# A change to a kernel

A Trainium2 kernel in raw Bass. Each change is traced through the code before it is run; then its result is given, and at the end why.

## The inputs

From the reference program:

~~~python
kernel_name = 'mk_vit_tower_postln_d2_tok_img768_r4_a0de96'
~~~

The reference program's inputs, by name, type and shape:

~~~text
x: float32 [64, 3, 96, 96]
L0_tok_ln_weight: float32 [3840]
L0_tok_ln_bias: float32 [3840]
L0_tok_proj_weight: float32 [192, 3840]
L0_tok_proj_bias: float32 [192]
L0_attn_dw_w: float32 [192, 1, 9]
L0_attn_pw_w: float32 [12, 16, 16]
L0_attn_pw_b: float32 [192]
L0_attn_ak_w: float32 [12, 9, 16]
L0_attn_ak_b: float32 [108]
L0_attn_pt_w: float32 [192, 192]
L0_attn_pt_b: float32 [192]
L0_ffn_gate_w: float32 [8, 192]
L0_ffn_w1: float32 [8, 512, 192]
L0_ffn_w2: float32 [8, 192, 512]
L0_ffn_w3: float32 [8, 512, 192]
L0_ffn_ws1: float32 [512, 192]
L0_ffn_ws2: float32 [192, 512]
L0_ffn_ws3: float32 [512, 192]
L1_attn_w_qkv: float32 [2304, 192]
L1_attn_w_out: float32 [192, 768]
L1_attn_b_out: float32 [192]
L1_attn_scale: float32 [12]
L1_ffn_ln_gamma: float32 [192]
L1_ffn_ln_beta: float32 [192]
L1_ffn_router_w: float32 [192, 8]
L1_ffn_w1: float32 [8, 192, 768]
L1_ffn_w2: float32 [8, 768, 192]
~~~

## The kernel

This version passes the check below. Parts that the changes do not touch are left out, as marked.

~~~python
import numpy as np
from contextlib import ExitStack
import concourse.bass as bass
# ... lines 4 to 9 stand in the diff
AX = mybir.AxisListType.X
P = 128
B, C, IMG, PATCH = 64, 3, 96, 16
GRID = IMG // PATCH
L = GRID * GRID
T = B * L
NT = T // P
D = 192
DB = D - P
WS = 256.0
SHIFTS = 5
PD = PATCH * PATCH * SHIFTS * C
CLASSES = ((5, 294), (5, 294), (4, 168), (3, 12), (1, 192))
KR = sum(n for _, n in CLASSES)
KC, NK = 120, KR // 120
EPS = 1e-5
H, K, IPG = 12, 9, 16
PAD = (K - 1) // 2
NTP = NT + 2 * PAD
HT = NT // 2
HTP = HT + 2 * PAD
HA = P // IPG
E = 8
HID0, HID1 = 512, 768
H1, DH = 12, 64
# ... lines 35 to 43 stand in the diff
ROW = D + 2
AHEAD = 2
class Chain:
    def __init__(self, eng, sem):
        self.eng, self.sem, self.n = eng, sem, 0
    def link(self, ins):
        self.n += 1
        ins.then_inc(self.sem, 1)
        self.eng.wait_ge(self.sem, self.n)
def rows(ap, n):
    return ap.rearrange("(a n) -> a n", a=1).to_broadcast([n, ap.shape[0]])
def five(nc, out, xh, xl, ah, al, b):
    nc.tensor.matmul(out, xh[:, 0], ah, start=True, stop=False)
    nc.tensor.matmul(out, xl[:, 0], ah, start=False, stop=False)
    nc.tensor.matmul(out, xh[:, 0], al, start=False, stop=False)
    nc.tensor.matmul(out, xh[:, 1], b, start=False, stop=False)
    return nc.tensor.matmul(out, xl[0:DB, 1], b[0:DB], start=False, stop=True)
def five_t(nc, out, ah, al, b, xh, xl):
    nc.tensor.matmul(out, ah, xh[:, 0], start=True, stop=False)
    nc.tensor.matmul(out, ah, xl[:, 0], start=False, stop=False)
    nc.tensor.matmul(out, al, xh[:, 0], start=False, stop=False)
    nc.tensor.matmul(out, b, xh[:, 1], start=False, stop=False)
    return nc.tensor.matmul(out, b[0:DB], xl[0:DB, 1], start=False, stop=True)
# ... lines 67 to 80 left out
def pipelined(eng, n, r, *stages):
    lead = max(a for a, _ in stages)
    def peeled(i):
        for a, f in stages:
            if 0 <= i + a < n:
                f(i + a, (i + a) % r, (i + a) // r)
    for i in range(-lead, 0):
        peeled(i)
    with eng.Fori(0, (n - lead) // r) as q:
        for u in range(r):
            for a, f in stages:
                f(r * q + u + a, (u + a) % r, q + (u + a) // r)
    for i in range((n - lead) // r * r, n):
        peeled(i)
def scope(nc, ctx, tag):
    sb = lambda n, s, d=F32: ctx.enter_context(nc.sbuf_tensor(tag + n, s, d))
    ps = lambda n, s, d=F32: ctx.enter_context(nc.psum_tensor(tag + n, s, d))
    def sem(n):
        SPENT.append(nc.alloc_semaphore(tag + n))
        return SPENT[-1]
    return sb, ps, sem
def patch_projection(nc, dr, h, ident):
    ctx = ExitStack()
    with ctx:
        sb, pst, sem = scope(nc, ctx, "pp_")
        x = [sb(f"x{u}", [P, KR]) for u in range(2)]
        xh, xl = sb("xh", [KC, 2, NK, P], F16), sb("xl", [KC, 2, NK, P], F16)
# ... lines 108 to 115 left out
        colsum, bias = sb("colsum", [P, D]), sb("bias", [P, D])
# ... lines 117 to 123 left out
        w_in, small_in = sem("w_in"), sem("small_in")
        x_in = [sem(f"x_in{u}") for u in range(2)]
        link = sem("link")
        ones_set, wsum_done, sums_done, centred, w_hi, w_ready = (
            sem(n) for n in ("ones_set", "wsum_done", "sums_done", "centred", "w_hi", "w_ready"))
        x_transposed, x_counted, hi_done, lo_done, xs_free, mm_done, acc_free = (
            sem(n) for n in ("x_transposed", "x_counted", "hi_done", "lo_done", "xs_free", "mm_done", "acc_free"))
        var_done, std_done = sem("var_done"), sem("std_done")
        block = ctx.enter_context(nc.Block())
        @block.sync
        def _(sp):
            sp.dma_start(wl[:], dr["tok_w"]).then_inc(w_in, 16)
            for u in range(2):
                sp.dma_start(x[u][:], dr["x"][u]).then_inc(x_in[u], 16)
            def load(t, u, i):
                sp.wait_ge(x_transposed, t + 1)
                sp.wait_ge(x_counted, t + 1)
                sp.dma_start(x[u][:], dr["x"][t + 2]).then_inc(x_in[u], 16)
# ... lines 142 to 146 left out
        def _(act):
            act.sem_inc(acc_free, AHEAD)
            for dst, name in ((lnw, "tok_lnw"), (lnb, "tok_lnb"), (negmult, "tok_negmult")):
                act.dma_start(dst[:], dr[name]).then_inc(small_in, 16)
            act.dma_start(pbias[:], dr["tok_b"].rearrange("(a n) -> a n", a=1)).then_inc(small_in, 16)
            act.dma_start(cw[:], rows(dr["tok_class"], P)).then_inc(small_in, 16)
            act.wait_ge(centred, 1)
            nc.scalar.activation(wh[:], wsum[:], ACT.Copy, scale=WS).then_inc(w_hi, 1)
            def split_hi(t, u, i):
                act.wait_ge(x_transposed, t + 1)
                act.wait_ge(mm_done, t + 1)
                nc.scalar.activation(xh[:, u], xt[u][:].rearrange("p (k q) -> p k q", k=NK), ACT.Copy).then_inc(hi_done, 1)
            def evacuate(t, u, i):
                act.wait_ge(mm_done, t + 1 + AHEAD)
                nc.scalar.activation(h[:, t, 0:D], acc[u][:, 0:D], ACT.Copy, scale=1.0 / WS).then_inc(acc_free, 1)
            skewed(act, NT, split_hi, evacuate)
            act.wait_ge(var_done, 1)
            nc.scalar.activation(rstd[:], rstd[:], ACT.Sqrt).then_inc(std_done, 1)
        @block.vector
        def _(dve):
            ch = Chain(dve, link)
            dve.sem_inc(lo_done, AHEAD)
            dve.wait_ge(w_in, 16)
            dve.wait_ge(small_in, 80)
# ... lines 171 to 186 left out
            ins.then_inc(centred, 1)
            dve.wait_ge(w_hi, 1)
            nc.vector.scalar_tensor_tensor(wlo[:], wsum[:], WS, wh[:], ALU.mult, ALU.subtract).then_inc(w_ready, 1)
            def count(t, u, i):
                dve.wait_ge(x_in[u], 16 * (i + 1))
                at = 0
# ... lines 193 to 198 left out
                nc.vector.tensor_tensor(xl[:, u], xt[u][:].rearrange("p (k q) -> p k q", k=NK), xh[:, u],
                                        ALU.subtract).then_inc(lo_done, 1)
            pairs(dve, NT, count)
            dve.wait_ge(lo_done, NT + AHEAD)
# ... lines 203 to 206 left out
            nc.vector.tensor_scalar(rstd[:], mv[:, :, 1], EPS, None, ALU.add).then_inc(var_done, 1)
            dve.wait_ge(std_done, 1)
            dve.wait_ge(acc_free, NT + AHEAD)
# ... lines 210 to 213 left out
        def _(pe):
            pe.sem_inc(mm_done, AHEAD)
# ... lines 216 to 222 left out
            def transpose(t, u, i):
                pe.wait_ge(x_in[u], 16 * (i + 1))
                pe.wait_ge(lo_done, t + 1)
                for k in range(NK):
                    ins = nc.tensor.transpose(xt[u][:, k * P:(k + 1) * P], x[u][:, k * KC:(k + 1) * KC], ident[:])
                ins.then_inc(x_transposed, 1)
            def project(t, u, i):
                pe.wait_ge(lo_done, t + 1 + AHEAD)
# ... lines 231 to 237 left out
def normalise(nc, z, h, xh, xl, ident16, tag, affine=None):
    ctx = ExitStack()
    with ctx:
        sb, pst, sem = scope(nc, ctx, tag)
# ... lines 242 to 245 left out
        link, var_done, std_done, h_done, hi_done, lo_done, t_done, t_used, gb_in = (
            sem(n) for n in ("link", "var_done", "std_done", "h_done", "hi_done", "lo_done", "t_done", "t_used", "gb_in"))
# ... lines 248 to 296 left out
            def transpose(t, u, i):
                pe.wait_ge(t_used, t + 1)
                for n, s in enumerate((sh, sh, sl, sl)):
                    ins = nc.tensor.transpose(ts[u][:, n, :], s[:, t, (n % 2) * P:(n % 2 + 1) * P], ident16[:])
                ins.then_inc(t_done, 1)
            pairs(pe, NT, transpose)
def dynamic_convolution(nc, dr, h, xh, xl):
    ctx = ExitStack()
    with ctx:
        sb, pst, sem = scope(nc, ctx, "dc_")
# ... lines 307 to 314 left out
        mx, rs = sb("mx", [P, NT * H]), sb("rs", [P, NT * H])
# ... lines 316 to 319 left out
        pv = [pst(f"pv{u}", [P, 512]) for u in range(2)]
        w_in, bias_in, w_hi, w_ready, link, plink = (sem(n) for n in ("w_in", "bias_in", "w_hi", "w_ready", "link", "plink"))
        x_ready, edges, conv_done, pw_done, ca_done, c_hi, c_lo = (
            sem(n) for n in ("x_ready", "edges", "conv_done", "pw_done", "ca_done", "c_hi", "c_lo"))
        k_done, k_out, v_done, v_out, centred, exp_done, halo, prod_done, prod_used = (
# ... lines 325 to 382 left out
        def _(dve):
# ... lines 384 to 389 left out
            def values(t, u, i):
                dve.wait_ge(v_done, t + 1)
                nc.vector.scalar_tensor_tensor(v[:, PAD + t, :], pv[u][:, 0:D], 1.0 / WS, ptb[:], ALU.mult, ALU.add).then_inc(v_out, 1)
# ... lines 393 to 425 left out
        def _(pe):
            pe.wait_ge(w_ready, 1)
            def values(t, u, i):
                pe.wait_ge(v_out, t + 1)
                five(nc, pv[u][:, 0:D], xh[:, :, t, :], xl[:, :, t, :], wh[:, O_PT:O_PT + D], wl[:, O_PT:O_PT + D],
                     wh[:, O_PT + D:]).then_inc(v_done, 1)
# ... lines 432 to 451 left out
def experts(nc, dr, x, h, xh, xl, idents, slots, sums, tag, hid, gated, shared):
    ident, tri, ones16 = idents
# ... lines 454 to 462 left out
    with ctx:
        sb, pst, sem = scope(nc, ctx, tag)
# ... lines 465 to 484 left out
        ph = [[pst(f"ph{u}{k}", [P, 512]) for k in range(2)] for u in range(2)]
        px = pst("px", [P, 512])
        pt = pst("pt", [P, nm * P])
        py = pst("py", [P, 512])
        w_in = [sem(f"w_in{u}") for u in range(2)]
        (w_split, w_hi, r_in, r_hi, r_ready, l_done, l_out, link, centred, exp_done, both_done, rank_done, consts_in) = (
            sem(n) for n in ("w_split", "w_hi", "r_in", "r_hi", "r_ready", "l_done", "l_out", "link", "centred", "exp_done",
                             "both_done", "rank_done", "consts_in"))
        fill_set, filled, rows_copied, rows_marked, routed, scattered, sums_in, y_seen = (
            sem(n) for n in ("fill_set", "filled", "rows_copied", "rows_marked", "routed", "scattered", "sums_in", "y_seen"))
        h_done, g_done, t_done, y_done = (sem(n) for n in ("h_done", "g_done", "t_done", "y_done"))
# ... lines 496 to 500 left out
        def _(sp):
# ... lines 502 to 513 left out
            def load(n, u, q):
                at = bass.ds(n * P, P)
# ... lines 516 to 549 left out
        def _(act):
# ... lines 551 to 567 left out
            def rows_hi(n, u, q):
                act.wait_ge(xt_done, n + 1)
                act.wait_ge(h_done, NS + n + 1)
                nc.scalar.activation(xsh[:, u % 2], px[:, 0:2 * P].rearrange("p (c q) -> p c q", c=2), ACT.Copy).then_inc(xh_done, 1)
            def silu_of(base):
                def silu(n, u, q):
                    v = u % 2
                    act.wait_ge(h_done, base + n + 1 + AHEAD)
                    if gated:
                        act.wait_ge(g_done, base + n + 1)
                        nc.scalar.activation(act_out[v][:], ph[v][0][:, 0:hid], ACT.Silu, scale=1.0 / WS).then_inc(silu_done, 1)
                    else:
                        act.wait_ge(t_done, base + n + 1)
                        nc.scalar.activation(g[v][:, 0:wcol], ph[v][0][:, 0:wcol], ACT.Silu, scale=1.0 / WS)
                        nc.scalar.activation(g[v][:, wcol:], ph[v][1][:, 0:wcol], ACT.Silu, scale=1.0 / WS).then_inc(g_done, 1)
                return silu
            def hidden_hi_of(base):
                def hidden_hi(n, u, q):
                    act.wait_ge(t_done, base + n + 1 + AHEAD)
                    act.wait_ge(y_done, base + n + 1)
                    nc.scalar.activation(gh[:, u % 2], pt[:].rearrange("p (m q) -> p m q", m=nm), ACT.Copy).then_inc(gh_done, 1)
# ... lines 589 to 593 left out
        def _(dve):
            ch = Chain(dve, link)
            dve.sem_inc(g_done, AHEAD)
            dve.sem_inc(l_out, AHEAD)
            for one in (y_out, gl_done, xl_done):
                dve.sem_inc(one, 1)
# ... lines 600 to 604 left out
            def logits(t, u, i):
                dve.wait_ge(l_done, t + 1)
                nc.vector.tensor_scalar(lg[:, t, :], ph[u][0][:, 0:E], 1.0 / WS, None, ALU.mult).then_inc(l_out, 1)
            def split_weights(v, i):
                e_ = E * shared if type(i) is int and v + 2 * i == 0 else v + 2 * i - shared
                dve.wait_ge(w_hi, v + 2 * i + 1)
# ... lines 611 to 613 left out
                nc.vector.scalar_tensor_tensor(w[:, e_, O_2L:COLS], st[:, 2 * nw:], WS, w[:, e_, O_2H:O_2L], ALU.mult, ALU.subtract).then_inc(w_split, 1)
# ... lines 615 to 618 left out
            dve.wait_ge(l_out, NT + AHEAD)
            over = lambda a, n: a.rearrange("p (n a) -> p n a", a=1).to_broadcast([a.shape[0], a.shape[1], n])
# ... lines 621 to 623 left out
            TT(lg[:], lg[:], over(m[:], E), ALU.subtract).then_inc(centred, 1)
            dve.wait_ge(exp_done, 1)
# ... lines 626 to 638 left out
            TT(both[:].rearrange("p e t -> p t e"), sel1[:], sel2[:], ALU.add).then_inc(both_done, 1)
# ... lines 640 to 672 left out
            def rows_lo(n, u, q):
                dve.wait_ge(xh_done, n + 1)
                dve.wait_ge(h_done, NS + n + 1)
                TT(xsl[:, u % 2], px[:, 0:2 * P].rearrange("p (c q) -> p c q", c=2), xsh[:, u % 2], ALU.subtract).then_inc(xl_done, 1)
            def gate_of(base):
                def gate(n, u, q):
                    v = u % 2
                    if gated:
                        dve.wait_ge(silu_done, base + n + 1)
                        dve.wait_ge(t_done, base + n + 1)
                        nc.vector.scalar_tensor_tensor(g[v][:], ph[v][1][:, 0:hid], 1.0 / WS, act_out[v][:], ALU.mult, ALU.mult).then_inc(g_done, 1)
                return gate
            def hidden_lo_of(base):
                def hidden_lo(n, u, q):
                    dve.wait_ge(gh_done, base + n + 1)
                    TT(gl[:, u % 2], pt[:].rearrange("p (m q) -> p m q", m=nm), gh[:, u % 2], ALU.subtract).then_inc(gl_done, 1)
                return hidden_lo
            def add_shared(n, u, q):
                dve.wait_ge(y_done, n + 1 + AHEAD)
                nc.vector.scalar_tensor_tensor(h[:, n, :], py[:, 0:D], 1.0 / WS, h[:, n, :], ALU.mult, ALU.add).then_inc(y_out, 1)
            def share(n, u, q):
                dve.wait_ge(y_done, NS + n + 1 + AHEAD)
# ... lines 695 to 702 left out
        def _(pe):
            for two in (h_done, t_done, y_done):
                pe.sem_inc(two, AHEAD)
            pe.wait_ge(r_ready, 1)
            def logits(t, u, i):
                pe.wait_ge(l_out, t + 1)
                five(nc, ph[u][0][:, 0:E], xh[:, :, t, :], xl[:, :, t, :], rh[:, 0, :], rl[:, 0, :], rh[:, 1, :]).then_inc(l_done, 1)
# ... lines 710 to 713 left out
            nc.tensor.matmul(ph[0][1][:, 0:E * NT], ones16[:], cols, start=True, stop=True).then_inc(rank_done, 1)
# ... lines 715 to 741 left out
            def turn_of(base):
                def turn(n, u, q):
                    v = u % 2
                    pe.wait_ge(g_done, base + n + 1 + AHEAD)
                    pe.wait_ge(gl_done, base + n + 1)
                    for k in range(nm):
                        ins = nc.tensor.transpose(pt[:, k * P:(k + 1) * P], g[v][:, k * P:(k + 1) * P], ident[:])
                    ins.then_inc(t_done, 1)
                return turn
            def rows_in(n, u, q):
                pe.wait_ge(x_in[u], 32 * (q + 1))
                pe.wait_ge(xl_done, n + 1)
                nc.tensor.transpose(px[:, 0:P], xb[u][:, 0:P], ident[:])
                nc.tensor.transpose(px[:, P:2 * P], xb[u][:, P:2 * P], ident[:]).then_inc(xt_done, 1)
            if shared:
                pe.wait_ge(w_split, 1)
                own = lambda n: E
                pipelined(pe, NS, 4, (2, first_of(0, lambda n, v: (xh[:, :, n, :], xl[:, :, n, :]), own)), (1, turn_of(0)), (0, second_of(0, own)))
            pe.wait_ge(w_split, ne)
            by_block = lambda n: pe.value_load(eb[0:1, bass.ds(n, 1)], min_val=0, max_val=E - 1)
            pipelined(pe, NB, R, (3, rows_in), (2, first_of(NS, sorted_rows, by_block)), (1, turn_of(NS)), (0, second_of(NS, by_block)))
def attention_weights(nc, dr, h, w, small):
    wqh, wql, wqb, woh, wol = w
    mask, isc, fold = small
    ctx = ExitStack()
# ... lines 767 to 779 stand in the diff
            sp.dma_start(wost[:], dr["at_wout"]).then_inc(w_in, 16)
        @block.scalar
        def _(act):
            act.wait_ge(w_in, 32)
            nc.scalar.activation(wqh[:], wst[:, 0], ACT.Copy, scale=WS)
            nc.scalar.activation(wqb[:], wst[:, 1], ACT.Copy, scale=WS)
            nc.scalar.activation(woh[:], wost[:], ACT.Copy, scale=WS).then_inc(w_hi, 1)
# ... lines 787 to 793 stand in the diff
            nc.vector.scalar_tensor_tensor(wol[:], wost[:], WS, woh[:], ALU.mult, ALU.subtract)
        @block.gpsimd
        def _(pool):
            pool.wait_ge(small_in, 64)
            nc.gpsimd.tensor_tensor(h[:], h[:], bout[:].rearrange("p (a n) -> p a n", a=1).to_broadcast([P, NT, D]), ALU.add)
def attention(nc, dr, h, xh, xl, ident):
# ... lines 800 to 1046 stand in the diff
        def _(pool):
            nc.gpsimd.memset(ident[:], 0.0).then_inc(const_set, 1)
            nc.gpsimd.memset(ident16[:], 0.0).then_inc(const_set, 1)
            nc.gpsimd.memset(ones16[:], 1.0).then_inc(const_set, 1)
            pool.wait_ge(const_set, 3)
            for m in (ident, ident16):
                nc.gpsimd.affine_select(out=m[:], in_=m[:], compare_op=ALU.not_equal, fill=1.0, base=0,
                                        pattern=[[-1, P]], channel_multiplier=1)
            nc.gpsimd.affine_select(out=tri[:], in_=ones16[:], compare_op=ALU.is_gt, fill=0.0, base=0,
                                    pattern=[[1, P]], channel_multiplier=-1)
def recycle_semaphores(nc):
    nc.clear_and_free_semaphores(SPENT)
    SPENT.clear()
    nc.all_engine_barrier()
def build(nc, dr, out, stage):
    SPENT.clear()
    with (nc.sbuf_tensor("h", [P, NT, D], F32) as h, nc.sbuf_tensor("ident", [P, P], F32) as ident,
          nc.sbuf_tensor("ident16", [P, P], F16) as ident16, ExitStack() as stack):
        tri = stack.enter_context(nc.sbuf_tensor("tri", [P, P], F16))
        ones16 = stack.enter_context(nc.sbuf_tensor("ones16", [P, P], F16))
        constants(nc, ident, ident16, tri, ones16)
        slots = nc.dram_tensor("slots", [NB * P, ROW], F32, kind="Internal").ap()
        sums = nc.dram_tensor("sums", [2 * T + RING * P, D], F32, kind="Internal").ap()
        xh = stack.enter_context(nc.sbuf_tensor("xh", [P, 2, NT, P], F16))
        xl = stack.enter_context(nc.sbuf_tensor("xl", [P, 2, NT, P], F16))
# ... lines 1072 to 1109 left out
def lay_out(inp):
# ... lines 1111 to 1132 left out
    pw, ak, pt = f["L0_attn_pw_w"], f["L0_attn_ak_w"], f["L0_attn_pt_w"].T
    w = np.zeros((P, 2 * P + 2 * HA * K + 2 * D), np.float32)
    heads_b = list(range(HA, H)) * 2
    for n in range(HA):
        r = slice(n * IPG, (n + 1) * IPG)
        for g, head in ((0, n), (1, heads_b[n])):
            w[r, g * P + n * IPG:g * P + (n + 1) * IPG] = pw[head].T
            w[r, 2 * P + (g * HA + n) * K:2 * P + (g * HA + n + 1) * K] = ak[head].T
    w[:, 2 * P + 2 * HA * K:2 * P + 2 * HA * K + D] = pt[:P]
    w[:, 2 * P + 2 * HA * K + D:] = np.concatenate([pt[P:], pt[P:]])
    d["dc_w"] = w
    wq = f["L1_attn_w_qkv"].T
    d["at_wqkv"] = np.stack([wq[:P], twice(wq)], 1)
    d["at_wout"] = f["L1_attn_w_out"].T.reshape(NM, P, D).transpose(1, 0, 2).reshape(P, NM * D)
    d["at_bout"] = f["L1_attn_b_out"]
# ... lines 1148 to 1154 stand in the diff
        return np.stack([r[:P], twice(r)], 1)
    def pack(first, second):
        return np.concatenate([first[:P], twice(first), second.reshape(-1, P, D).transpose(1, 0, 2).reshape(P, -1)], 1)
    d["f0_router"] = router(f["L0_ffn_gate_w"].T)
    d["f0_w"] = np.stack([pack(np.concatenate([a.T, c.T], 1), b.T) for a, b, c in
                          [(f["L0_ffn_w1"][e], f["L0_ffn_w2"][e], f["L0_ffn_w3"][e]) for e in range(E)]
                          + [(f["L0_ffn_ws1"], f["L0_ffn_ws2"], f["L0_ffn_ws3"])]])
    d["f1_router"] = router(f["L1_ffn_router_w"])
    d["f1_w"] = np.stack([pack(f["L1_ffn_w1"][e], f["L1_ffn_w2"][e]) for e in range(E)])
    return {k: np.ascontiguousarray(v) for k, v in d.items()}
STAGE = 9
def kernel(**inputs):
    import concourse.bacc as bacc
    from concourse.bass_utils import run_bass_kernel_spmd as run
    d = lay_out(inputs)
    nc = bacc.Bacc("TRN2", target_bir_lowering=False, num_devices=1)
    dr = {k: nc.dram_tensor("in_" + k, v.shape, mybir.dt.from_np(v.dtype), kind="ExternalInput").ap() for k, v in d.items()}
# ... lines 1172 to 1175 left out
~~~

## The check

Each version is built for the chip and then run in the instruction-level simulator with its race detector on. The run must end, and the outputs must be finite and agree with the reference within bounds. A version can fail by a data race, a semaphore race, a deadlock, NaN or inf, wrong values, a read of memory that it has not written, or a refusal by the build. The simulator fills memory that was never written with NaN and refuses most reads of bytes that still belong to an earlier tile.

## Change 1, to the kernel above

~~~diff
--- before.py
+++ after.py
@@ -4,6 +4,7 @@
 from concourse import mybir
 F32 = mybir.dt.float32
 F16 = mybir.dt.float16
+BF16 = mybir.dt.bfloat16
 I32 = mybir.dt.int32
 ALU = mybir.AluOpType
 ACT = mybir.ActivationFunctionType
@@ -35,9 +36,8 @@
 INNER = H1 * DH
 NM = INNER // P
 PAIR = 2 * L
-PG = 32
-NPG = P // PG
-GP = PG // 4
+PAIRS = B // 2
+GP = 4
 NEG = -1e30
 NB = 2 * T // P + E - 1
 RING = 6
@@ -767,13 +767,13 @@
     with ctx:
         sb, pst, sem = scope(nc, ctx, "aw_")
         wst, wost = sb("wst", [P, 2, 3 * INNER]), sb("wost", [P, NM * D])
-        bout = sb("bout", [P, D])
-        w_in, small_in, w_hi, link = (sem(n) for n in ("w_in", "small_in", "w_hi", "link"))
+        bout, mst = sb("bout", [P, D]), sb("mst", [2, (1 + H1 // 2) * PAIR])
+        w_in, small_in, w_hi, isc_inv = (sem(n) for n in ("w_in", "small_in", "w_hi", "isc_inv"))
         block = ctx.enter_context(nc.Block())
         @block.sync
         def _(sp):
             sp.dma_start(bout[:], rows(dr["at_bout"], P)).then_inc(small_in, 16)
-            sp.dma_start(mask[:], dr["at_mask"]).then_inc(small_in, 16)
+            sp.dma_start(mst[:], dr["at_mask"]).then_inc(small_in, 16)
             sp.dma_start(isc[:], dr["at_scale"]).then_inc(small_in, 16)
             sp.dma_start(fold[:], dr["at_fold"]).then_inc(small_in, 16)
             sp.dma_start(wst[:], dr["at_wqkv"]).then_inc(w_in, 16)
@@ -787,7 +787,10 @@
         @block.vector
         def _(dve):
             dve.wait_ge(small_in, 64)
-            nc.vector.reciprocal(isc[:], isc[:])
+            nc.vector.tensor_copy(mask[:], mst[:])
+            nc.vector.reciprocal(isc[:], isc[:]).then_inc(isc_inv, 1)
+            dve.wait_ge(isc_inv, 1)
+            nc.vector.tensor_scalar(isc[:], isc[:], 1.0 / WS, None, ALU.mult)
             dve.wait_ge(w_hi, 1)
             nc.vector.scalar_tensor_tensor(wql[:], wst[:, 0], WS, wqh[:], ALU.mult, ALU.subtract)
             nc.vector.scalar_tensor_tensor(wqb[DB:P], wst[DB:P, 1], WS, wqb[DB:P], ALU.mult, ALU.subtract)
@@ -800,247 +803,234 @@
     ctx = ExitStack()
     with ctx:
         sb, pst, sem = scope(nc, ctx, "at_")
-        GT = PG * NT
-        HG = GT // 2
+        GT = GP * PAIR
         NH = H1 // 2
         W6 = NH * PAIR
+        HALF = INNER // 2
         wqh, wql, wqb = (sb(n, [P, 3 * INNER], F16) for n in ("wqh", "wql", "wqb"))
         woh, wol = sb("woh", [P, NM * D], F16), sb("wol", [P, NM * D], F16)
-        mask, isc, fold = sb("mask", [PAIR, PAIR]), sb("isc", [P, NM]), sb("fold", [P, P])
+        mask, isc, fold = sb("mask", [2, PAIR + W6], BF16), sb("isc", [P, NM]), sb("fold", [P, P])
         attention_weights(nc, dr, h, (wqh, wql, wqb, woh, wol), (mask, isc, fold))
         oh, ol = sb("oh", [P, NM, NT, P], F16), sb("ol", [P, NM, NT, P], F16)
-        xgh, xgl = sb("xgh", [P, 2, GT], F16), sb("xgl", [P, 2, GT], F16)
-        qk = sb("qk", [P, 2 * NM, GT])
-        qkh, qkl = sb("qkh", [P, 2 * NM, GT], F16), sb("qkl", [P, 2 * NM, GT], F16)
+        xgh, xgl = sb("xgh", [P, 2, T], F16), sb("xgl", [P, 2, T], F16)
+        qk = [sb(f"qk{u}", [P, 2 * NM, GT]) for u in range(2)]
+        ss = [sb(f"ss{u}", [P, 2, GT]) for u in range(2)]
+        sq = [sb(f"sq{u}", [P, GT]) for u in range(2)]
         eps = sb("eps", [P, 1])
-        sq = [sb(f"sq{u}", [P, HG]) for u in range(2)]
-        ss = sb("ss", [P, 2, 2, HG])
+        qs = [sb(f"qs{u}", [P, 2 * NM, PAIR]) for u in range(2)]
+        qsh, qsl = sb("qsh", [P, 2, 2 * NM, PAIR], F16), sb("qsl", [P, 2, 2 * NM, PAIR], F16)
         vh, vl = sb("vh", [PAIR, 2, INNER], F16), sb("vl", [PAIR, 2, INNER], F16)
         sm = [sb(f"sm{u}", [PAIR, 2, W6]) for u in range(2)]
         mx, rs = [[sb(f"{n}{u}", [PAIR, H1]) for u in range(2)] for n in ("mx", "rs")]
-        ph, pl = sb("ph", [PAIR, 2, W6], F16), sb("pl", [PAIR, 2, W6], F16)
-        pss = [pst(f"pss{u}", [P, 512]) for u in range(2)]
-        pv = [pst(f"pv{u}", [P, 512]) for u in range(2)]
-        pt = [pst(f"pt{u}", [P, 512]) for u in range(2)]
-        po = [pst(f"po{u}", [P, 512]) for u in range(2)]
-        (p_done, p_out, sq_done, sq_used, ss_done, fold_done, root_done, rn_done, scaled, qk_hi, qk_lo) = (sem(n) for n in (
-            "p_done", "p_out", "sq_done", "sq_used", "ss_done", "fold_done", "root_done", "rn_done", "scaled", "qk_hi", "qk_lo"))
-        (v_done, v_hi, v_lo, s_done, s_out, mx_done, centred, exp_done, rs_done, prob_done, t_done, t_hi, t_lo, o_done, o_hi, o_lo, rs_inv, rn_ready) = (
-            sem(n) for n in ("v_done", "v_hi", "v_lo", "s_done", "s_out", "mx_done", "centred", "exp_done", "rs_done", "prob_done",
-                             "t_done", "t_hi", "t_lo", "o_done", "o_hi", "o_lo", "rs_inv", "rn_ready"))
-        eps_set, grouped = sem("eps_set"), sem("grouped")
-        NP = 4 * NM
+        ph, pl = sb("ph", [PAIR, 2, 2, W6], F16), sb("pl", [PAIR, 2, 2, W6], F16)
+        pq = pst("pq", [P, 512])
+        pss = pst("pss", [P, 2, 512])
+        pv = pst("pv", [P, 2, 512])
+        pt = pst("pt", [P, 2, 512])
+        po = pst("po", [P, 512])
+        pq_done, pq_out, sq_done, sq_used, root_done, rn_done, rn_ready = (sem(n) for n in (
+            "pq_done", "pq_out", "sq_done", "sq_used", "root_done", "rn_done", "rn_ready"))
+        USES = 2 * NM + 2
+        qk_lo, s_done, t_done, o_done = (sem(n) for n in ("qk_lo", "s_done", "t_done", "o_done"))
+        centred, v_lo, t_lo, o_lo = (sem(n) for n in ("centred", "v_lo", "t_lo", "o_lo"))
+        scaled, qk_hi, mx_done, exp_done, rs_done, rs_inv, prob_done, v_done, v_hi, t_hi, o_hi = (sem(n) for n in (
+            "scaled", "qk_hi", "mx_done", "exp_done", "rs_done", "rs_inv", "prob_done", "v_done", "v_hi", "t_hi", "o_hi"))
+        eps_set, grouped, p_done, p_out = (sem(n) for n in ("eps_set", "grouped", "p_done", "p_out"))
         block = ctx.enter_context(nc.Block())
-        tiles = lambda x, c, lo, n, p, np_: x[:, c, lo:lo + n, bass.ds(p, np_)]
         head = lambda hd: ((hd % 2) * DH, hd // 2)
+        heads = lambda a: a.rearrange("p a (m n) -> p (a m) n", n=PAIR)
+        over = lambda a: a[:].rearrange("p (n a) -> p n a", a=1).to_broadcast([PAIR, H1, PAIR])
+        def use_of(u, place):
+            k = 5 * (u % GP) + place
+            return {12: 12, 14: 13}.get(k) if k >= 2 * NM else k
         @block.tensor
         def _(pe):
-            with pe.Fori(0, NPG) as g:
-                for n in range(NP):
-                    m, hf = n // 2, n % 2
-                    pe.wait_ge(p_out, g * NP + n + 1)
-                    c = slice(m * P, (m + 1) * P)
-                    if n == 0:
-                        pe.wait_ge(grouped, g + 1)
-                    xs = [x[:, :, hf * HG:(hf + 1) * HG] for x in (xgh, xgl)]
-                    five_t(nc, pv[n % 2][:, 0:HG], wqh[:, c], wql[:, c], wqb[:, c], *xs).then_inc(p_done, 1)
-                for n in range(4):
-                    pe.wait_ge(ss_done, g * 4 + n + 1)
-                    pe.wait_ge(root_done, g * 4 + n + 1)
-                    nc.tensor.matmul(pt[n % 2][:, 0:HG], fold[:], ss[:, n // 2, n % 2, :], start=True, stop=True).then_inc(fold_done, 1)
-                pe.wait_ge(qk_lo, g * 2 * NM + 2 * NM + 1)
-                def scores(j):
-                    pe.wait_ge(v_lo, g * GP + j + 1)
-                    for half in range(2):
-                        ins = None
-                        xs = [x[:, :, j * PAIR:(j + 1) * PAIR] for x in (xgh, xgl)]
-                        c = slice(2 * INNER + half * (INNER // 2), 2 * INNER + (half + 1) * (INNER // 2))
-                        ins = five(nc, pv[half][0:PAIR, 0:INNER // 2], *xs, wqh[:, c], wql[:, c], wqb[:, c])
-                    ins.then_inc(v_done, 1)
-                    pe.wait_ge(s_out, g * GP + j + 1)
-                    for hd in range(H1):
-                        o, m = head(hd)
-                        out = pss[hd % 2][0:PAIR, m * PAIR:(m + 1) * PAIR]
-                        part = lambda t, mm: t[o:o + DH, mm, j * PAIR:(j + 1) * PAIR]
-                        for k, (a, b) in enumerate(((qkh, qkh), (qkl, qkh), (qkh, qkl))):
-                            ins = nc.tensor.matmul(out, part(a, m), part(b, NM + m), start=(k == 0), stop=(k == 2))
-                    ins.then_inc(s_done, 1)
-                def mix(j):
-                    pe.wait_ge(prob_done, g * GP + j + 1)
-                    pe.wait_ge(t_lo, g * GP + j + 1)
-                    for hd in range(H1):
-                        ins = nc.tensor.transpose(pt[hd % 2][0:PAIR, hd // 2 * PAIR:(hd // 2 + 1) * PAIR],
-                                                  sm[j % 2][:, hd % 2, hd // 2 * PAIR:(hd // 2 + 1) * PAIR], ident[0:PAIR, 0:PAIR])
-                    ins.then_inc(t_done, 1)
-                    pe.wait_ge(t_lo, g * GP + j + 2)
-                    pe.wait_ge(o_lo, g * GP + j + 1)
-                    for hd in range(H1):
-                        o, m = head(hd)
-                        out = po[0][o:o + DH, m * PAIR:(m + 1) * PAIR]
-                        for k, (a, b) in enumerate(((vh, ph), (vl, ph), (vh, pl))):
-                            ins = nc.tensor.matmul(out, a[:, j % 2, hd * DH:(hd + 1) * DH], b[:, hd % 2, m * PAIR:(m + 1) * PAIR],
-                                                   start=(k == 0), stop=(k == 2))
-                    ins.then_inc(o_done, 1)
-                scores(0)
-                for j in range(GP):
-                    if j + 1 < GP:
-                        scores(j + 1)
-                    mix(j)
-            pe.wait_ge(o_hi, NPG * GP)
-            pe.wait_ge(o_lo, NPG * GP + 1)
+            pe.wait_ge(grouped, 1)
+            def ahead(place):
+                def step(n, u, q):
+                    k, g, v = use_of(u, place), 2 * q + u // GP, u // GP
+                    if k is None:
+                        return
+                    pe.wait_ge(pq_out, g * USES + k + 1)
+                    if k < 2 * NM:
+                        c = slice(k * P, (k + 1) * P)
+                        xs = [x[:, :, bass.ds(g * GT, GT)] for x in (xgh, xgl)]
+                        five_t(nc, pq[:, 0:GT], wqh[:, c], wql[:, c], wqb[:, c], *xs).then_inc(pq_done, 1)
+                    else:
+                        i = k - 2 * NM
+                        pe.wait_ge(sq_used, g * 2 * NM + (i + 1) * NM + AHEAD)
+                        nc.tensor.matmul(pq[:, 0:GT], fold[:], ss[v][:, i, :], start=True, stop=True).then_inc(pq_done, 1)
+                return (7, step)
+            def scores(n, u, q):
+                v = u % 2
+                pe.wait_ge(qk_lo, n + 1 + AHEAD)
+                pe.wait_ge(centred, n + 1)
+                for par in range(2):
+                    nc.tensor.matmul(pss[0:PAIR, par, 0:W6], mask[:, 0:PAIR], mask[:, PAIR:], start=True, stop=False)
+                for hd in range(H1):
+                    o, m = head(hd)
+                    for k, (a, b) in enumerate(((qsh, qsh), (qsl, qsh), (qsh, qsl))):
+                        ins = nc.tensor.matmul(pss[0:PAIR, hd % 2, m * PAIR:(m + 1) * PAIR], a[o:o + DH, v, m, :], b[o:o + DH, v, NM + m, :],
+                                               start=False, stop=(k == 2 and hd >= H1 - 2))
+                ins.then_inc(s_done, 1)
+            def values(n, u, q):
+                pe.wait_ge(v_lo, n + 1)
+                xs = [x[:, :, bass.ds(n * PAIR, PAIR)] for x in (xgh, xgl)]
+                for half in range(2):
+                    c = slice(2 * INNER + half * HALF, 2 * INNER + (half + 1) * HALF)
+                    ins = five(nc, pv[0:PAIR, half, 0:HALF], *xs, wqh[:, c], wql[:, c], wqb[:, c])
+                ins.then_inc(v_done, 1)
+            def turn(n, u, q):
+                pe.wait_ge(prob_done, n + 1)
+                pe.wait_ge(t_lo, n + 1)
+                for hd in range(H1):
+                    c = slice(hd // 2 * PAIR, (hd // 2 + 1) * PAIR)
+                    ins = nc.tensor.transpose(pt[0:PAIR, hd % 2, c], sm[u % 2][:, hd % 2, c], ident[0:PAIR, 0:PAIR])
+                ins.then_inc(t_done, 1)
+            def mix(n, u, q):
+                v = u % 2
+                pe.wait_ge(t_lo, n + 2)
+                pe.wait_ge(v_lo, n + 2)
+                pe.wait_ge(o_lo, n + 1)
+                for hd in range(H1):
+                    o, m = head(hd)
+                    for k, (a, b) in enumerate(((vh, ph), (vl, ph), (vh, pl))):
+                        ins = nc.tensor.matmul(po[o:o + DH, m * PAIR:(m + 1) * PAIR], a[:, v, hd * DH:(hd + 1) * DH],
+                                               b[:, v, hd % 2, m * PAIR:(m + 1) * PAIR], start=(k == 0), stop=(k == 2))
+                ins.then_inc(o_done, 1)
+            pipelined(pe, PAIRS, 2 * GP, ahead(0), (2, scores), ahead(1), (1, values), ahead(2), (1, turn), ahead(3), (0, mix), ahead(4))
+            pe.wait_ge(o_hi, PAIRS)
+            pe.wait_ge(o_lo, PAIRS + 1)
             def project(t, u, i):
-                pe.wait_ge(p_out, NPG * NP + t + 1)
+                pe.wait_ge(p_out, t + 1)
                 for k, (a, b) in enumerate(((oh, woh), (ol, woh), (oh, wol))):
                     for m in range(NM):
-                        ins = nc.tensor.matmul(pv[u][:, 0:D], a[:, m, t, :], b[:, m * D:(m + 1) * D], start=(k == m == 0), stop=(k == 2 and m == NM - 1))
+                        ins = nc.tensor.matmul(pv[:, u, 0:D], a[:, m, t, :], b[:, m * D:(m + 1) * D], start=(k == m == 0), stop=(k == 2 and m == NM - 1))
                 ins.then_inc(p_done, 1)
             pairs(pe, NT, project)
         @block.scalar
         def _(act):
-            act.sem_inc(p_out, AHEAD)
-            act.sem_inc(root_done, AHEAD)
-            with act.Fori(0, NPG) as g:
-                for n in range(NP):
-                    m, hf = n // 2, n % 2
-                    act.wait_ge(p_done, g * NP + n + 1)
-                    act.wait_ge(sq_used, g * NP + n + 1)
-                    if n == 0:
-                        act.wait_ge(qk_lo, g * 2 * NM + 1)
-                        act.wait_ge(scaled, g * 2 * NM + 1)
-                    to = ss[:, m // NM, hf, :] if m % NM == 0 else sq[n % 2][:]
-                    nc.scalar.activation(to, pv[n % 2][:, 0:HG], ACT.Square, scale=1.0 / WS).then_inc(sq_done, 1)
-                    nc.scalar.activation(qk[:, m, hf * HG:(hf + 1) * HG], pv[n % 2][:, 0:HG], ACT.Copy, scale=1.0 / WS).then_inc(p_out, 1)
-                for n in range(4):
-                    act.wait_ge(fold_done, g * 4 + n + 1)
-                    nc.scalar.activation(ss[:, n // 2, n % 2, :], pt[n % 2][:, 0:HG], ACT.Sqrt).then_inc(root_done, 1)
-                act.wait_ge(root_done, g * 4 + 4 + AHEAD)
-                act.wait_ge(eps_set, 1)
-                nc.scalar.activation(ss[:], ss[:], ACT.Sqrt, bias=eps[:]).then_inc(rn_done, 1)
-                for m in range(2 * NM):
-                    act.wait_ge(scaled, g * 2 * NM + m + 2)
-                    if m == 0:
-                        act.wait_ge(s_done, g * GP + 1)
-                    nc.scalar.activation(qkh[:, m, :], qk[:, m, :], ACT.Copy).then_inc(qk_hi, 1)
-                def values(j):
-                    n = g * GP + j
-                    act.wait_ge(v_done, n + 2)
-                    act.wait_ge(o_done, n + 1)
-                    for half in range(2):
-                        ins = nc.scalar.activation(vh[:, j % 2, half * (INNER // 2):(half + 1) * (INNER // 2)], pv[half][0:PAIR, 0:INNER // 2], ACT.Copy, scale=1.0 / WS)
-                    ins.then_inc(v_hi, 1)
-                def probabilities(j):
-                    n = g * GP + j
-                    act.wait_ge(centred, n + 1)
-                    nc.scalar.activation(sm[j % 2][:], sm[j % 2][:], ACT.Exp).then_inc(exp_done, 1)
-                def transposed(j):
-                    n = g * GP + j
-                    act.wait_ge(t_done, n + 1 + AHEAD)
-                    act.wait_ge(o_done, n + AHEAD)
-                    for par in range(2):
-                        ins = nc.scalar.activation(ph[:, par, :], pt[par][0:PAIR, 0:W6], ACT.Copy)
-                    ins.then_inc(t_hi, 1)
-                    act.wait_ge(o_done, n + 1 + AHEAD)
-                    nc.scalar.activation(oh[:, :, :, bass.ds(g * PG + 4 * j, 4)], po[0][:, 0:W6].rearrange("p (m t q) -> p m t q", m=NM, q=4), ACT.Copy).then_inc(o_hi, 1)
-                values(0)
-                probabilities(0)
-                for j in range(GP):
-                    if j + 1 < GP:
-                        values(j + 1)
-                        probabilities(j + 1)
-                    transposed(j)
+            act.sem_inc(pq_out, 1)
+            def ahead(place):
+                def step(n, u, q):
+                    k, g, v = use_of(u, place), 2 * q + u // GP, u // GP
+                    if k is None:
+                        return
+                    act.wait_ge(pq_done, g * USES + k + 1)
+                    if k < 2 * NM:
+                        act.wait_ge(sq_used, g * 2 * NM + k + 1)
+                        to = ss[v][:, k // NM, :] if k % NM == 0 else sq[k % 2][:]
+                        nc.scalar.activation(to, pq[:, 0:GT], ACT.Square, scale=1.0 / WS).then_inc(sq_done, 1)
+                        nc.scalar.activation(qk[v][:, k, :], pq[:, 0:GT], ACT.Copy, scale=isc[:, k:k + 1] if k < NM else 1.0 / WS).then_inc(pq_out, 1)
+                    else:
+                        nc.scalar.activation(ss[v][:, k - 2 * NM, :], pq[:, 0:GT], ACT.Copy).then_inc(pq_out, 1)
+                return (7, step)
+            def roots(n, u, q):
+                if u % GP == GP - 1:
+                    g, v = 2 * q + u // GP, u // GP
+                    act.wait_ge(pq_out, (g + 1) * USES + 1)
+                    nc.scalar.activation(ss[v][:], ss[v][:], ACT.Sqrt).then_inc(root_done, 1)
+                    act.wait_ge(root_done, g + 1)
+                    nc.scalar.activation(ss[v][:], ss[v][:], ACT.Sqrt, bias=eps[:]).then_inc(rn_done, 1)
+            def scaled_hi(n, u, q):
+                act.wait_ge(scaled, n + 1)
+                act.wait_ge(s_done, n + 1)
+                nc.scalar.activation(qsh[:, u % 2], qs[u % 2][:], ACT.Copy).then_inc(qk_hi, 1)
+            def values_hi(n, u, q):
+                act.wait_ge(v_done, n + 1)
+                act.wait_ge(o_done, n + 1)
+                nc.scalar.activation(vh[:, u % 2].rearrange("p (a n) -> p a n", a=2), pv[0:PAIR, :, 0:HALF], ACT.Copy, scale=1.0 / WS).then_inc(v_hi, 1)
+            def exponentials(n, u, q):
+                act.wait_ge(centred, n + 2)
+                nc.scalar.activation(sm[u % 2][:], sm[u % 2][:], ACT.Exp).then_inc(exp_done, 1)
+            def turned_hi(n, u, q):
+                act.wait_ge(t_done, n + 1 + AHEAD)
+                act.wait_ge(o_done, n + 1)
+                nc.scalar.activation(ph[:, u % 2], pt[0:PAIR, :, 0:W6], ACT.Copy).then_inc(t_hi, 1)
+            def mixed_hi(n, u, q):
+                act.wait_ge(o_done, n + 1 + AHEAD)
+                nc.scalar.activation(oh[:, :, :, bass.ds(n * 4, 4)], po[:, 0:W6].rearrange("p (m t q) -> p m t q", m=NM, q=4), ACT.Copy).then_inc(o_hi, 1)
+            act.wait_ge(eps_set, 1)
+            pipelined(act, PAIRS, 2 * GP, ahead(0), (3, scaled_hi), ahead(1), (1, values_hi), (2, exponentials), ahead(2),
+                      (1, turned_hi), (7, roots), ahead(3), (0, mixed_hi), ahead(4))
         @block.vector
         def _(dve):
+            dve.sem_inc(p_out, AHEAD)
+            for one in (centred, v_lo, t_lo, o_lo):
+                dve.sem_inc(one, 1)
             nc.vector.memset(eps[:], 1e-8).then_inc(eps_set, 1)
-            with dve.Fori(0, NPG) as g:
-                dve.wait_ge(v_done, g * GP + 1)
-                for a, b in ((xgh, xh), (xgl, xl)):
-                    for c in range(2):
-                        ins = nc.vector.tensor_copy(a[:, c, :].rearrange("f (j t q) -> f j t q", t=NT, q=4),
-                                                    b[:, c, :, bass.ds(g * PG, PG)].rearrange("f t (j q) -> f j t q", q=4))
-                ins.then_inc(grouped, 1)
-                dve.wait_ge(rn_done, g + 1)
-                nc.vector.reciprocal(ss[:], ss[:]).then_inc(rn_ready, 1)
-                dve.wait_ge(rn_ready, g + 1)
-                for m in range(2 * NM):
-                    w = qk[:, m, :].rearrange("p (a n) -> p a n", a=2)
-                    if m < NM:
-                        ins = nc.vector.scalar_tensor_tensor(w, w, isc[:, m:m + 1], ss[:, 0], ALU.mult, ALU.mult)
-                    else:
-                        ins = nc.vector.tensor_tensor(w, w, ss[:, 1], ALU.mult)
-                    ins.then_inc(scaled, 1)
-                def scores(j):
-                    n = g * GP + j
-                    s = sm[j % 2]
-                    dve.wait_ge(v_hi, n + 1)
-                    for half in range(2):
-                        c = slice(half * (INNER // 2), (half + 1) * (INNER // 2))
-                        ins = nc.vector.scalar_tensor_tensor(vl[:, j % 2, c], pv[half][0:PAIR, 0:INNER // 2], 1.0 / WS, vh[:, j % 2, c], ALU.mult, ALU.subtract)
-                    ins.then_inc(v_lo, 1)
-                    dve.wait_ge(s_done, n + 2)
-                    dve.wait_ge(t_done, n + 1)
-                    mk = mask[:].rearrange("p (a n) -> p a n", a=1).to_broadcast([PAIR, NH, PAIR])
-                    for par in range(2):
-                        ins = nc.vector.tensor_tensor(s[:, par, :].rearrange("p (m n) -> p m n", m=NH), pss[par][0:PAIR, 0:W6].rearrange("p (m n) -> p m n", m=NH), mk, ALU.add)
-                    ins.then_inc(s_out, 1)
-                    dve.wait_ge(s_out, n + 2)
-                    nc.vector.tensor_reduce(mx[j % 2][:], s[:].rearrange("p a (m n) -> p (a m) n", n=PAIR), AX, ALU.max).then_inc(mx_done, 1)
-                    dve.wait_ge(mx_done, n + 1)
-                    s3 = s[:].rearrange("p a (m n) -> p (a m) n", n=PAIR)
-                    nc.vector.tensor_tensor(s3, s3, mx[j % 2][:].rearrange("p (n a) -> p n a", a=1).to_broadcast([PAIR, H1, PAIR]), ALU.subtract).then_inc(centred, 1)
-                def sums(j):
-                    n = g * GP + j
-                    dve.wait_ge(exp_done, n + 1)
-                    nc.vector.tensor_reduce(rs[j % 2][:], sm[j % 2][:].rearrange("p a (m n) -> p (a m) n", n=PAIR), AX, ALU.add).then_inc(rs_done, 1)
-                    dve.wait_ge(rs_done, n + 1)
-                    nc.vector.reciprocal(rs[j % 2][:], rs[j % 2][:]).then_inc(rs_inv, 1)
-                def transposed(j):
-                    n = g * GP + j
-                    dve.wait_ge(t_hi, n + 1)
-                    for par in range(2):
-                        ins = nc.vector.tensor_tensor(pl[:, par, :], pt[par][0:PAIR, 0:W6], ph[:, par, :], ALU.subtract)
-                    ins.then_inc(t_lo, 1)
-                    dve.wait_ge(o_hi, n + 1)
-                    at = bass.ds(g * PG + 4 * j, 4)
-                    nc.vector.tensor_tensor(ol[:, :, :, at], po[0][:, 0:W6].rearrange("p (m t q) -> p m t q", m=NM, q=4), oh[:, :, :, at], ALU.subtract).then_inc(o_lo, 1)
-                scores(0)
-                sums(0)
-                for j in range(GP):
-                    if j + 1 < GP:
-                        scores(j + 1)
-                        sums(j + 1)
-                    transposed(j)
+            for a, b in ((xgh, xh), (xgl, xl)):
+                for c in range(2):
+                    ins = nc.vector.tensor_copy(a[:, c, :].rearrange("f (s t q) -> f s t q", t=NT, q=4),
+                                                b[:, c].rearrange("f t (s q) -> f s t q", q=4))
+            ins.then_inc(grouped, 1)
+            def roots(n, u, q):
+                if u % GP == GP - 1:
+                    g, v = 2 * q + u // GP, u // GP
+                    dve.wait_ge(rn_done, g + 1)
+                    nc.vector.reciprocal(ss[v][:], ss[v][:]).then_inc(rn_ready, 1)
+            def scale(n, u, q):
+                g, v, j = 2 * q + u // GP, u // GP, u % GP
+                c = slice(j * PAIR, (j + 1) * PAIR)
+                if j == 0:
+                    dve.wait_ge(rn_ready, g + 1)
+                dve.wait_ge(qk_lo, n + 1)
+                for i in range(2):
+                    m = slice(i * NM, (i + 1) * NM)
+                    ins = nc.vector.tensor_tensor(qs[u % 2][:, m, :], qk[v][:, m, c], ss[v][:, i:i + 1, c].to_broadcast([P, NM, PAIR]), ALU.mult)
+                ins.then_inc(scaled, 1)
+            def centre(n, u, q):
+                v = u % 2
+                s = pss[0:PAIR, :, 0:W6].rearrange("p a (m n) -> p a m n", n=PAIR)
+                dve.wait_ge(s_done, n + 1 + AHEAD)
+                nc.vector.tensor_reduce(mx[v][:].rearrange("p (a m) -> p a m", a=2), s, AX, ALU.max).then_inc(mx_done, 1)
+                dve.wait_ge(mx_done, n + 1)
+                dve.wait_ge(t_done, n + 1)
+                nc.vector.tensor_tensor(sm[v][:].rearrange("p a (m n) -> p a m n", n=PAIR), s,
+                                        mx[v][:].rearrange("p (a m n) -> p a m n", a=2, n=1).to_broadcast([PAIR, 2, NH, PAIR]), ALU.subtract).then_inc(centred, 1)
+            def values_lo(n, u, q):
+                dve.wait_ge(v_hi, n + 1)
+                two = lambda a: a.rearrange("p (a n) -> p a n", a=2)
+                nc.vector.scalar_tensor_tensor(two(vl[:, u % 2]), pv[0:PAIR, :, 0:HALF], 1.0 / WS, two(vh[:, u % 2]), ALU.mult, ALU.subtract).then_inc(v_lo, 1)
+            def sums(n, u, q):
+                v = u % 2
+                dve.wait_ge(exp_done, n + 1)
+                nc.vector.tensor_reduce(rs[v][:], heads(sm[v][:]), AX, ALU.add).then_inc(rs_done, 1)
+                dve.wait_ge(rs_done, n + 1)
+                nc.vector.reciprocal(rs[v][:], rs[v][:]).then_inc(rs_inv, 1)
+            def turned_lo(n, u, q):
+                dve.wait_ge(t_hi, n + 1)
+                nc.vector.tensor_tensor(pl[:, u % 2], pt[0:PAIR, :, 0:W6], ph[:, u % 2], ALU.subtract).then_inc(t_lo, 1)
+            def mixed_lo(n, u, q):
+                dve.wait_ge(o_hi, n + 1)
+                at = bass.ds(n * 4, 4)
+                nc.vector.tensor_tensor(ol[:, :, :, at], po[:, 0:W6].rearrange("p (m t q) -> p m t q", m=NM, q=4), oh[:, :, :, at], ALU.subtract).then_inc(o_lo, 1)
+            pipelined(dve, PAIRS, 2 * GP, (3, scale), (2, centre), (1, values_lo), (2, sums), (1, turned_lo), (0, mixed_lo), (7, roots))
             def project(t, u, i):
-                dve.wait_ge(p_done, NPG * NP + t + 1)
-                nc.vector.scalar_tensor_tensor(h[:, t, :], pv[u][:, 0:D], 1.0 / WS, h[:, t, :], ALU.mult, ALU.add).then_inc(p_out, 1)
+                dve.wait_ge(p_done, t + 1)
+                nc.vector.scalar_tensor_tensor(h[:, t, :], pv[:, u, 0:D], 1.0 / WS, h[:, t, :], ALU.mult, ALU.add).then_inc(p_out, 1)
             pairs(dve, NT, project)
         @block.gpsimd
         def _(pool):
-            pool.sem_inc(sq_used, AHEAD)
-            pool.sem_inc(t_done, AHEAD)
-            pool.sem_inc(o_done, AHEAD)
-            for one in (v_lo, s_out, t_lo, o_lo, qk_lo, scaled, s_done, v_done):
-                pool.sem_inc(one, 1)
-            with pool.Fori(0, NPG) as g:
-                for n in range(NP):
-                    m, hf = n // 2, n % 2
-                    to = ss[:, m // NM, hf, :]
-                    pool.wait_ge(sq_done, g * NP + n + 1)
-                    if m % NM == 0:
+            for two in (sq_used, qk_lo, s_done, t_done, o_done):
+                pool.sem_inc(two, AHEAD)
+            def ahead(n, u, q):
+                g, v = 2 * q + u // GP, u // GP
+                for k in range(5 * (u % GP), min(5 * (u % GP) + 5, 2 * NM)):
+                    pool.wait_ge(sq_done, g * 2 * NM + k + 1)
+                    pool.wait_ge(sq_used, g * 2 * NM + k + AHEAD)
+                    if k % NM == 0:
                         pool.sem_inc(sq_used, 1)
-                        continue
-                    nc.gpsimd.tensor_tensor(to, to, sq[n % 2][:], ALU.add).then_inc(sq_used, 1)
-                    if m % NM == NM - 1:
-                        pool.wait_ge(sq_used, g * NP + n + 1 + AHEAD)
-                        pool.sem_inc(ss_done, 1)
-                for m in range(2 * NM):
-                    pool.wait_ge(qk_hi, g * 2 * NM + m + 1)
-                    nc.gpsimd.tensor_tensor(qkl[:, m, :], qk[:, m, :], qkh[:, m, :], ALU.subtract).then_inc(qk_lo, 1)
-                def scale(j):
-                    pool.wait_ge(rs_inv, g * GP + j + 1)
-                    s3 = sm[j % 2][:].rearrange("p a (m n) -> p (a m) n", n=PAIR)
-                    nc.gpsimd.tensor_tensor(s3, s3, rs[j % 2][:].rearrange("p (n a) -> p n a", a=1).to_broadcast([PAIR, H1, PAIR]), ALU.mult).then_inc(prob_done, 1)
-                for j in range(GP):
-                    scale(j)
+                    else:
+                        to = ss[v][:, k // NM, :]
+                        nc.gpsimd.tensor_tensor(to, to, sq[k % 2][:], ALU.add).then_inc(sq_used, 1)
+            def scaled_lo(n, u, q):
+                pool.wait_ge(qk_hi, n + 1)
+                nc.gpsimd.tensor_tensor(qsl[:, u % 2], qs[u % 2][:], qsh[:, u % 2], ALU.subtract).then_inc(qk_lo, 1)
+            def probabilities(n, u, q):
+                pool.wait_ge(rs_inv, n + 1)
+                nc.gpsimd.tensor_tensor(heads(sm[u % 2][:]), heads(sm[u % 2][:]), over(rs[u % 2]), ALU.mult).then_inc(prob_done, 1)
+            pipelined(pool, PAIRS, 2 * GP, (3, scaled_lo), (2, probabilities), (7, ahead))
 def constants(nc, ident, ident16, tri, ones16):
     with nc.semaphore("const_set") as const_set, nc.Block() as block:
         @block.gpsimd
@@ -1148,7 +1138,8 @@
     d["at_scale"] = np.repeat(f["L1_attn_scale"].reshape(NM, 2).T, DH, 0)
     d["at_fold"] = np.tile(np.eye(DH, dtype=np.float32), (2, 2))
     image = np.arange(PAIR) % 4 // 2
-    d["at_mask"] = np.where(image[:, None] == image, 0, NEG).astype(np.float32)
+    own = (image == np.arange(2)[:, None]).astype(np.float32)
+    d["at_mask"] = np.concatenate([own, np.tile((1 - own) * NEG, (1, H1 // 2))], 1).astype(np.float32)
     d["f1_gamma"], d["f1_beta"] = f["L1_ffn_ln_gamma"], f["L1_ffn_ln_beta"]
     d["consts"] = np.concatenate([np.arange(E, 0, -1), P * np.arange(NT), np.arange(NB)]).astype(np.float32)
     def router(r):
~~~

### Trace

1. Hunks in order.
- `BF16` is added. `PG`/`NPG` go; `PAIRS = 32`, `GP = 4`.
- `attention_weights`: `mst` [2, 504] staging, a bf16 `mask`, semaphore `isc_inv`, `isc` also multiplied by 1/WS.
- `attention` buffers: whole-token `xgh`/`xgl`, doubled `qk`, `ss`, `sq`, `qs`, `qsh`/`qsl`, `ph`/`pl`. PSUM is now `pq`, `pss`, `pv`, `pt`, `po`.
- All five engine programs are rewritten through `pipelined(…, 32, 8, …)`, lead 7, with new semaphore seeds.
- `lay_out`: `at_mask` becomes two rows.

2. Space. PSUM: 1+2+2+2+1 = 8 banks, with `W6` = 432 and `HALF` = 384 each inside 512. SBUF per partition: the printed outer tensors total 33536. Weights with mask, isc and fold total 19976; oh/ol 55296; xg 18432; qk 27648; ss 4608; sq 2304; qs 6912; qsh/qsl 6912; vh/vl 6144; sm 6912; mx/rs 192; ph/pl 6912; eps 4. The sum is 195788, against about 212992. Growth inside `attention` is about 4.2 KB. Unseen outer allocations cannot be added, but 17 KB remains.

3. Mask values. `own[i,p]` is 1 where the image of p is i. The product is the sum over i of own[i,p]·(1-own[i,c])·NEG: 0 for the same image, -1e30 otherwise. The columns number 72+6·72 = 504, matching `mst` and `mask`. bf16 holds this magnitude. `small_in` counts four DMAs, 64, before `tensor_copy(mask, mst)`. The `isc` read-after-write is closed by `dve.wait_ge(isc_inv, 1)`. Later, q is scaled by `isc[:, k:k+1]` = 1/(scale·WS), equal to the old two factors; k uses 1/WS.

4. Does accumulation survive the head matmuls? `start=True` on the mask clears its bank for partitions 0-95 and sets the bits on 432 columns. Every head matmul has `start=False`, so it adds. Nothing else starts in those banks before `s_done`. `stop` has no effect on hardware, as the Trainium skill's PSUM page says.

5. Row tiles. The mask matmul into bank `par=1` uses rows from partition 0; head 1 there uses rows 64-127. The PSUM page warns that different row tiles must not write one bank at once. Between the two stand three head-0 matmuls on rows 0-63, sharing the mask's rows. TensorE matmuls start and complete in program order, so head 1 starts after head 0, which has to follow the mask through the same rows. Later heads keep even in bank 0 and odd in bank 1. Overlap at the pipeline tail is not excluded in words; it remains the least comfortable place.

6. Loop arithmetic. `(32-7)//8` = 3: peeled -7..-1, loop 0..23, tail 24..31. Stage n gets u = n%8 and q = n//8, so g = n//4 and v = g%2. Uses are k=0..4 at n=4g, 5..9 at 4g+1, 10, 11, 12, 13 at 4g+2, and none at 4g+3. That is 14 = `USES`. `roots` runs at i=4g-4 and `scale(4g)` at i=4g-3, after it.

7. The `pq` chain. `pq_out` is seeded 1; PE waits g·14+k+1, so use k-1 is evacuated. `sq_used` is seeded 2; act waits g·12+k+1, so sq of k-2 is consumed. For fold 0 PE waits 12g+6+2, and for fold 1 12g+12+2: exactly all adds. Pool waits 12g+k+2 before each bare `sem_inc`, so the increments are ordered.

8. Deadlock at a dense trip, i=4g-7 (k=0..4)? Act's place 2 needs pool's k=0. Pool reaches `ahead` after `probabilities(i+2)`, which needs DVE `sums(i+2)`, act `exponentials(i+2)`, `centre(i+2)` and PE `scores(i+2)`. `sums` also follows `values_lo(i+1)`, hence `values_hi` and PE `values(i+1)`. PE reaches values after place 1, which needs only use 0 evacuated. Exponentials precede act's place 2. No cycle. At k=13, PE place 4 needs pool's k=10 and 11, whose squares sit at act places 0 and 1; also open.

9. Scores loop. `scores(n)` waits `qk_lo` n+3 (seed 2, so n+1 real) and `centred` n+1 (seed 1, so n real): `pss` is free. `scale(n)` waits `qk_lo` n+1, so pair n-2 is consumed before `qs` is overwritten. `scaled_hi(n)` waits `s_done` n+1, so `scores(n-2)` has finished with `qsh`/`qsl`. At n=0 all pass on seeds; at n=31 they need 34, 32, 32 and 32, all reachable.

10. Softmax. `centre(n)` waits `t_done` n+1, so `turn(n-2)` has read `sm[v]`. `mx` is waited before use. Exp waits `centred` n+2, `centre(n)` itself. `rs` reuse follows from `turn(n-2)` after `prob_done`. The subtract has one PSUM input and three free dimensions.

11. `pt`, `pv`, `po`. `turn(n)` waits `t_lo` n+1, n real. Act reads first, then DVE after `t_hi`, so their bank reads never coincide. `values`/`v_hi`/`v_lo` and `mix`/`o_hi`/`o_lo` have the same shape. `ph` and `vh` of n wait `o_done` n+1, so `mix(n-2)` is done. `mix(n)` waits `t_lo` and `v_lo` n+2, n+1 real.

12. Is `qk[v]`/`ss[v]` overwritten for g+2 too soon? Act begins that at i=4g+1. At i=4g it ran `scaled_hi(4g+3)`, which waited `scaled` 4g+4, the last scale of group g. Closed by `act.wait_ge(scaled, n + 1)`. `ss` goes Square, adds, fold, copy, two roots and reciprocal, each behind a wait.

13. Seeds. Pool seeds `t_done`, `s_done` and `o_done`; the first PE increment of each follows `qk_lo` or `prob_done` from pool, after the seeds. DVE seeds precede `grouped`. No wait can be met by an alternative increment.

14. Grouping and projection. `(s t q)` gives pair s partitions 4s..4s+3 of all 18 tiles; `ds(n*4, 4)` writes back the same. `project` starts after `o_hi` 32 and `o_lo` 33, and `v_lo` 33 was waited in `mix(31)`, so `pv` is idle. `p_out` seeded 2 and `p_done` from 0 match.

15. Weighing. No count, slot or value disagrees. The remaining risks are the row-tile change in `pss` bank 1 and builder acceptance of a pointer scale on Copy, which the ScalarE page permits for ACTIVATE. The riskiest new access is the rewrite of `qk[v]` two groups later, closed by `act.wait_ge(scaled, n + 1)`. The forecast is a pass.

Verdict before the run: it passes the check (chance of passing: 77 in 100).

### Result

The version passed the check.

## Why change 1 passed

A near version failed with a data race:

~~~text
RaceCondition: Single-core race (core 0)
READ(at_ss0) without proper synchronization with prior op WRITE(at_ss0) which is Pool instruction #131, but this READ is only synchronized with Pool instructions through #130.
Prior Instruction I-8476 :  PL TensorTensor wait:S[at_sq_done]>=2 out=[dt.float32@at_ss0_set:[[576, 128], [1, 288]]] in=[dt.float32@at_ss0_set:[[576, 128], [1, 288]], dt.float32@at_sq1_set:[[288, 128], [1, 288]]] op=AluOpType.add  update:S[at_sq_used]++1
[cut]
~~~

From that version to this one:

~~~diff
--- before.py
+++ after.py
@@ -872,5 +872,5 @@
                     for k, (a, b) in enumerate(((qsh, qsh), (qsl, qsh), (qsh, qsl))):
                         ins = nc.tensor.matmul(pss[0:PAIR, hd % 2, m * PAIR:(m + 1) * PAIR], a[o:o + DH, v, m, :], b[o:o + DH, v, NM + m, :],
-                                               start=False, stop=(k == 2))
+                                               start=False, stop=(k == 2 and hd >= H1 - 2))
                 ins.then_inc(s_done, 1)
             def values(n, u, q):
@@ -1019,6 +1019,6 @@
                 for k in range(5 * (u % GP), min(5 * (u % GP) + 5, 2 * NM)):
                     pool.wait_ge(sq_done, g * 2 * NM + k + 1)
+                    pool.wait_ge(sq_used, g * 2 * NM + k + AHEAD)
                     if k % NM == 0:
-                        pool.wait_ge(sq_used, g * 2 * NM + k + AHEAD)
                         pool.sem_inc(sq_used, 1)
                     else:
~~~

The easiest place to break is Pool's running sum of squares. Adds k=1..5 of a group do `to, to, sq[k % 2][:]` on one `ss[v]` slice and adds k=7..11 on the other, so, after the first add on a slice, add k reads what add k-1 wrote. `pool.wait_ge(sq_used, g * 2 * NM + k + AHEAD)` keeps it right: the seed is 2 and each k adds one, so the value 12g+k+2 needs every earlier step complete. The near version had this wait only inside `if k % NM == 0`, leaving the adds k=1..5 and 7..11 without it.

Its message names I-8476, Pool #131, which waits `at_sq_done` >= 2 and reads `at_sq1`: the k=1 add of group 0. A read of `at_ss0` was covered only through #130. The reader is cut; it is likely Pool's k=2 add, whose `sq_done` wait covers ScalarE's k=2 Square and, through that Square's own `sq_used` wait, Pool's work only through k=0.

With that reader, the message shows the checker's rule: issue order on Pool does not order a dependent read. The GPSIMD page states that hazard for partitions written by a different core. Here all operands cover the same 128 partitions from the same start, so harm on a chip is unclear and not run.

The trace in hindsight. The forecast was right, but no step closed the place where the near version broke. Step 7 came closest: it read the `sq_used` wait only as ordering "each bare `sem_inc`" and never asked whether one add sees the previous add's write to `ss[v]`.

Step 1 is false in "All five engine programs": the attention block has four, for TensorE, ScalarE, VectorE and Pool.

Step 9 is false in "At n=0 all pass on seeds": `scores(0)` waits for `qk_lo` 3 while the seed is 2, so one real increment is needed.

Step 5 rested on a guess about overlap at the pipeline tail. The result settles that the checker accepts those matmuls and the pointer scale on Copy; it settles nothing about row tiles on the chip. The space sum, 195788, recounts correctly, with unseen outer allocations left open.

To carry over. When Pool accumulates in place across consecutive instructions, check that a wait that covers the previous add's completion or an explicit drain stands before each add after the first, and that no branch skips it for such an add; a wait for its fresh input does not cover it where, as here, that input's producer had waited only for an older add.
